# Shortening the hand-over from the projection loop to the decay scan: chunk-decay scratch layout and its store, order of the last projection, gate and head-decay work

A Trainium2 kernel in raw Bass, reviewed for correctness before it was run.

## The reference

~~~python
import numpy as np
import jax
import jax.numpy as jnp
def _softmax(x, axis=-1):
    return jax.nn.softmax(x, axis=axis)
def _gelu(x):
    return jax.nn.gelu(x, approximate=True)
def _silu(x):
    return jax.nn.silu(x)
def _sigmoid(x):
    return jax.nn.sigmoid(x)
def _layernorm(x, axis=-1, eps=1e-05):
    m = jnp.mean(x, axis=axis, keepdims=True)
    v = jnp.var(x, axis=axis, keepdims=True)
    return (x - m) / jnp.sqrt(v + eps)
def _scatter_add(tgt, idx, src, axis=0):
    return tgt.at[idx].add(src)
def _segment_sum(src, seg, n):
    return jax.ops.segment_sum(src, seg, n)
kernel_name = 'mk_audio_tower_d1_tok_audfeat1024_r4_abd26c'
def setup_inputs(seed: int=0):
    np.random.seed(seed)
    _w = jnp.asarray
    def _rec_inputs():
        import jax
        import jax.numpy as jnp
        _rk = jax.random.key(seed)
        x = -0.000125008 + 0.999885 * jax.random.normal(jax.random.fold_in(_rk, 1), (16, 2048, 64), jnp.float32)
        return x
    x = _rec_inputs()
    def _L0_tok_setup():
        import jax, jax.numpy as jnp
        import numpy as np
        PATCH_LEN = 16
        STRIDE = 8
        D_MODEL = 256
        INPUT_DIM = 64
        B, L = (64, 2048)
        PATCH_DIM = INPUT_DIM * PATCH_LEN
        EPS = 1e-05
        def _patchify(x):
            n_patches = (L - PATCH_LEN) // STRIDE + 1
            starts = jnp.arange(n_patches) * STRIDE
            idx = starts[:, None] + jnp.arange(PATCH_LEN)
            patches = x[:, idx, :]
            patches = jnp.transpose(patches, (0, 1, 3, 2))
            return patches.reshape(x.shape[0], n_patches, PATCH_DIM)
        key = jax.random.key(seed)
        k1, k2, k3 = jax.random.split(key, 3)
        x = jax.random.normal(k1, (B, L, INPUT_DIM), dtype=jnp.float32)
        W = jax.random.normal(k2, (PATCH_DIM, D_MODEL), dtype=jnp.float32) / np.sqrt(PATCH_DIM)
        b = jnp.zeros((D_MODEL,), dtype=jnp.float32)
        gamma = jnp.ones((PATCH_DIM,), dtype=jnp.float32)
        beta = jnp.zeros((PATCH_DIM,), dtype=jnp.float32)
        return {'x': x, 'W': W, 'b': b, 'gamma': gamma, 'beta': beta}
    _L0_tok_all = _L0_tok_setup()
    _L0_tok_in = {k: v for k, v in _L0_tok_all.items() if k in ('W', 'b', 'gamma', 'beta')}
    del _L0_tok_all
    def _L0_attn_setup():
        import jax, jax.numpy as jnp
        import numpy as np
        import math
        B, S, D, H, DH = (4, 512, 256, 8, 64)
        SCALE = 1.0 / math.sqrt(DH)
        EPS = 1e-08
        def _xavier(key, shape, gain):
            std = gain * np.sqrt(2.0 / (shape[0] + shape[1]))
            return (jax.random.normal(key, shape, jnp.float32) * std).astype(jnp.float32)
        def _stable_lse(a, b):
            m = jnp.maximum(a, b)
            return m + jnp.log1p(jnp.exp(-jnp.abs(a - b)))
        key = jax.random.key(seed)
        ks = jax.random.split(key, 7)
        return {'x': jax.random.normal(ks[0], (B, S, D), jnp.float32), 'W_q': _xavier(ks[1], (H * DH, D), 0.1), 'W_k': _xavier(ks[2], (H * DH, D), 0.1), 'W_v': _xavier(ks[3], (D, D), 1.0), 'W_alpha_w': jax.random.normal(ks[4], (H * DH, D), jnp.float32) * 0.01, 'W_alpha_b': jnp.ones((H * DH,), jnp.float32), 'W_o': _xavier(ks[5], (D, D), 0.1)}
    _L0_attn_all = _L0_attn_setup()
    _L0_attn_in = {k: v for k, v in _L0_attn_all.items() if k in ('W_q', 'W_k', 'W_v', 'W_alpha_w', 'W_alpha_b', 'W_o')}
    del _L0_attn_all
    def _L0_ffn_setup():
        import jax, jax.numpy as jnp
        import numpy as np
        B, T, E, C, H, G = (2, 512, 8, 256, 512, 16)
        key = jax.random.key(seed)
        ks = jax.random.split(key, 7)
        return {'hidden_states': jax.random.normal(ks[0], (B, T, C), jnp.float32), 'w_red': jax.random.normal(ks[1], (C, G), jnp.float32) * 0.02, 'wg': jax.random.normal(ks[2], (E, G), jnp.float32), 'W1': jax.random.normal(ks[3], (E, C, H), jnp.float32) * 0.02, 'b1': jax.random.normal(ks[4], (E, H), jnp.float32) * 0.02, 'W2': jax.random.normal(ks[5], (E, H, C), jnp.float32) * 0.02, 'b2': jax.random.normal(ks[6], (E, C), jnp.float32) * 0.02}
    _L0_ffn_all = _L0_ffn_setup()
    _L0_ffn_in = {k: v for k, v in _L0_ffn_all.items() if k in ('w_red', 'wg', 'W1', 'b1', 'W2', 'b2')}
    del _L0_ffn_all
    return {'x': x, 'L0_tok_W': _L0_tok_in['W'], 'L0_tok_b': _L0_tok_in['b'], 'L0_tok_gamma': _L0_tok_in['gamma'], 'L0_tok_beta': _L0_tok_in['beta'], 'L0_attn_W_q': _L0_attn_in['W_q'], 'L0_attn_W_k': _L0_attn_in['W_k'], 'L0_attn_W_v': _L0_attn_in['W_v'], 'L0_attn_W_alpha_w': _L0_attn_in['W_alpha_w'], 'L0_attn_W_alpha_b': _L0_attn_in['W_alpha_b'], 'L0_attn_W_o': _L0_attn_in['W_o'], 'L0_ffn_w_red': _L0_ffn_in['w_red'], 'L0_ffn_wg': _L0_ffn_in['wg'], 'L0_ffn_W1': _L0_ffn_in['W1'], 'L0_ffn_b1': _L0_ffn_in['b1'], 'L0_ffn_W2': _L0_ffn_in['W2'], 'L0_ffn_b2': _L0_ffn_in['b2']}
def reference(x, L0_tok_W, L0_tok_b, L0_tok_gamma, L0_tok_beta, L0_attn_W_q, L0_attn_W_k, L0_attn_W_v, L0_attn_W_alpha_w, L0_attn_W_alpha_b, L0_attn_W_o, L0_ffn_w_red, L0_ffn_wg, L0_ffn_W1, L0_ffn_b1, L0_ffn_W2, L0_ffn_b2):
    import jax
    import jax.numpy as jnp
    def _L0_tok_ref(x, W, b, gamma, beta):
        import jax, jax.numpy as jnp
        import numpy as np
        PATCH_LEN = 16
        STRIDE = 8
        D_MODEL = 256
        INPUT_DIM = 64
        B, L = (64, 2048)
        PATCH_DIM = INPUT_DIM * PATCH_LEN
        EPS = 1e-05
        def _patchify(x):
            n_patches = (L - PATCH_LEN) // STRIDE + 1
            starts = jnp.arange(n_patches) * STRIDE
            idx = starts[:, None] + jnp.arange(PATCH_LEN)
            patches = x[:, idx, :]
            patches = jnp.transpose(patches, (0, 1, 3, 2))
            return patches.reshape(x.shape[0], n_patches, PATCH_DIM)
        p = _patchify(x)
        mu = jnp.mean(p, axis=-1, keepdims=True)
        var = jnp.mean(jnp.square(p - mu), axis=-1, keepdims=True)
        p_norm = (p - mu) * jax.lax.rsqrt(var + EPS) * gamma + beta
        return jnp.einsum('bnk,kd->bnd', p_norm, W) + b
    def _L0_attn_ref(x, W_q, W_k, W_v, W_alpha_w, W_alpha_b, W_o):
        import jax, jax.numpy as jnp
        import numpy as np
        import math
        B, S, D, H, DH = (4, 512, 256, 8, 64)
        SCALE = 1.0 / math.sqrt(DH)
        EPS = 1e-08
        def _xavier(key, shape, gain):
            std = gain * np.sqrt(2.0 / (shape[0] + shape[1]))
            return (jax.random.normal(key, shape, jnp.float32) * std).astype(jnp.float32)
        def _stable_lse(a, b):
            m = jnp.maximum(a, b)
            return m + jnp.log1p(jnp.exp(-jnp.abs(a - b)))
        Bx, Sx, _ = x.shape
        q = (x @ W_q.T).reshape(Bx, Sx, H, DH)
        k = (x @ W_k.T).reshape(Bx, Sx, H, DH)
        v = x @ W_v.T
        b = (q * k).sum(-1) * SCALE
        alpha = (x @ W_alpha_w.T + W_alpha_b).reshape(Bx, Sx, H, DH)
        a = -jax.nn.softplus(alpha).sum(-1)
        vs = jnp.sign(v)
        vs = jnp.where(vs == 0, jnp.ones_like(vs), vs)
        vl = jnp.log(jnp.abs(v) + EPS)
        ln0 = b[:, 0]
        nm0 = b[:, 0, :, None] + vl[:, 0, None, :]
        sg0 = jnp.broadcast_to(vs[:, 0, None, :], nm0.shape)
        y0 = (sg0 * jnp.exp(nm0 - ln0[..., None])).sum(-2)
        def step(carry, inp):
            ln, nm, sg = carry
            a_t, b_t, vl_t, vs_t = inp
            ln = _stable_lse(a_t + ln, b_t)
            dec = a_t[..., None] + nm
            new = b_t[..., None] + vl_t[:, None, :]
            m = jnp.maximum(dec, new)
            ssum = sg * jnp.exp(dec - m) + vs_t[:, None, :] * jnp.exp(new - m)
            nsg = jnp.sign(ssum)
            nsg = jnp.where(nsg == 0, jnp.ones_like(nsg), nsg)
            nm = m + jnp.log(jnp.abs(ssum) + EPS)
            y = (nsg * jnp.exp(nm - ln[..., None])).sum(-2)
            return ((ln, nm, nsg), y)
        xs = (jnp.moveaxis(a[:, 1:], 1, 0), jnp.moveaxis(b[:, 1:], 1, 0), jnp.moveaxis(vl[:, 1:], 1, 0), jnp.moveaxis(vs[:, 1:], 1, 0))
        _, ys = jax.lax.scan(step, (ln0, nm0, sg0), xs)
        y = jnp.concatenate([y0[:, None, :], jnp.moveaxis(ys, 0, 1)], axis=1)
        return y @ W_o.T
    def _L0_ffn_ref(hidden_states, w_red, wg, W1, b1, W2, b2):
        import jax, jax.numpy as jnp
        import numpy as np
        B, T, E, C, H, G = (2, 512, 8, 256, 512, 16)
        b, t, c = hidden_states.shape
        x = hidden_states.reshape(-1, c)
        x_red = x @ w_red
        wg_n = wg / jnp.maximum(jnp.linalg.norm(wg, axis=1, keepdims=True), 0.0001)
        logits = x_red @ wg_n.T
        gates = jax.nn.softmax(logits, axis=1)
        scores = jnp.max(gates, axis=1)
        idx = jnp.argmax(gates, axis=1)
        h = jnp.einsum('nc,ech->neh', x, W1) + b1[None]
        h = jnp.take_along_axis(h, idx[:, None, None], axis=1)[:, 0, :]
        h = jax.nn.gelu(h, approximate=False)
        o = jnp.einsum('nh,ehc->nec', h, W2) + b2[None]
        o = jnp.take_along_axis(o, idx[:, None, None], axis=1)[:, 0, :]
        o = o * scores[:, None]
        return o.reshape(b, t, c)
    h = _L0_tok_ref(x, L0_tok_W, L0_tok_b, L0_tok_gamma, L0_tok_beta)
    h = h + _L0_attn_ref(_layernorm(h, axis=-1), L0_attn_W_q, L0_attn_W_k, L0_attn_W_v, L0_attn_W_alpha_w, L0_attn_W_alpha_b, L0_attn_W_o)
    h = h + _L0_ffn_ref(_layernorm(h, axis=-1), L0_ffn_w_red, L0_ffn_wg, L0_ffn_W1, L0_ffn_b1, L0_ffn_W2, L0_ffn_b2)
    return h
_drawn_inputs = setup_inputs
def setup_inputs(seed=0):
    import zlib
    import numpy as np
    out = dict(_drawn_inputs(seed))
    spreads = {'L0_tok_b': (0.0, 0.1),
     'L0_tok_gamma': (1.0, 0.2),
     'L0_tok_beta': (0.0, 0.1),
     'L0_attn_W_alpha_b': (1.0, 0.6)}
    factors = {'L0_attn_W_q': 64.0,
     'L0_attn_W_k': 64.0,
     'L0_ffn_w_red': 5.156,
     'L0_ffn_wg': 5.201,
     'L0_ffn_W1': 5.155,
     'L0_ffn_b1': 8.0,
     'L0_ffn_W2': 5.01,
     'L0_ffn_b2': 8.0,
     'L0_attn_W_alpha_w': 4.801}
    for name, (base, spread) in spreads.items():
        noise = np.random.default_rng([zlib.crc32(name.encode()), seed]).standard_normal(out[name].shape)
        drawn = base * np.exp(spread * noise) if base else spread * noise
        out[name] = jnp.asarray(drawn.astype(out[name].dtype))
    for name, factor in factors.items():
        out[name] = (out[name] * factor).astype(out[name].dtype)
    return out
~~~

## The kernel before

This version passed the check below.

Parts that the change does not touch are left out, as marked.

~~~python
from contextlib import ExitStack
import numpy as np
import concourse.bass as bass
from concourse import mybir
F32 = mybir.dt.float32
F16 = mybir.dt.float16
I32 = mybir.dt.int32
U32 = mybir.dt.uint32
ALU = mybir.AluOpType
ACT = mybir.ActivationFunctionType
AX = mybir.AxisListType.X
P = 128
B, L, DIN = 16, 2048, 64
STRIDE, PATCH = 8, 16
GROUP = STRIDE * DIN
NG = L // STRIDE
NTOK = (L - PATCH) // STRIDE + 1
KG = GROUP // P
KC = 2 * KG
D = 256
DC = D // P
HEADS, DH = 8, 64
HD = HEADS * DH
E, FF = 8, 512
FC = FF // P
TILES = 2 * B
CH = 32
NCH = 2 * P // CH
CT = P // CH
ROWC = D + 2
SLOTS = (B * NTOK + E * (P - 1)) // P
RING = 6
ROUNDS, REST = divmod(SLOTS, RING)
LN_EPS = 1e-5
V_EPS = 1e-8
NEG = -1.0e30
OUT_OF_RANGE = 1 << 20
ROUND = 1.5 * 2 ** 23
WS = 64.0
SPAN = CH + 1
class Steps:
    def __init__(self, engine, sem, per):
        self.engine, self.sem, self.per = engine, sem, per
    def begin(self, n):
        self.base, self.done = n * self.per, 0
    def step(self, instruction):
        instruction.then_inc(self.sem, 1)
        self.done += 1
    def settle(self, hold=lambda engine, value: value):
        self.engine.wait_ge(self.sem, hold(self.engine, self.base + self.done))
    def end(self):
        assert self.done == self.per, (self.done, self.per)
def build(nc, x, tok_W, tok_b, tok_gamma, tok_beta, W_q, W_k, W_v, W_aw, W_ab, W_o,
          w_red, wg, W1, b1, W2, b2, out):
    with ExitStack() as ctx:
        def sb(name, shape, dt=F32):
            return ctx.enter_context(nc.sbuf_tensor(name, shape, dt))
        def sem(name):
            return ctx.enter_context(nc.semaphore(name))
        token_rows = nc.dram_tensor("token_rows", [B, NTOK, ROWC], F32, kind="Internal").ap()
        lam_by_chunk = nc.dram_tensor("lam_by_chunk", [B, NCH, HEADS, SPAN], F32, kind="Internal").ap()
        lam_by_head = nc.dram_tensor("lam_by_head", [B * HEADS, 2 * P], F32, kind="Internal").ap()
        out_rows = out.rearrange("b n d -> (b n) d")
        banks = ctx.enter_context(nc.psum_tensor("banks", [P, 8, 512], F32))
        rows = sb("rows", [P, TILES, ROWC])
        vo = sb("vo", [P, TILES, D])
        w1h = sb("w1h", [P, E * DC, FF], F16)
        w1l = sb("w1l", [P, E * DC, FF], F16)
        w2h = sb("w2h", [P, E * FC, D], F16)
        w2l = sb("w2l", [P, E * FC, D], F16)
        bsum = sb("bsum", [P, 2, B * HEADS])
        asum = sb("asum", [P, 2, B * HEADS])
        wrg = sb("wrg", [P, DC, E])
        ident = sb("ident", [P, P])
        shift = sb("shift", [P, P])
        corner = sb("corner", [P, P])
        ones = sb("ones", [P, P])
        before = sb("before", [P, P])
        chunk_mask = sb("chunk_mask", [P, CT, CH])
        mask4 = sb("mask4", [P, CT, HEADS])
        last_row = sb("last_row", [P, 1])
        decay_in = sb("decay_in", [P, HEADS, SPAN])
        head_state_in = sb("head_state_in", [P, 2 * P])
        one_col = sb("one_col", [P, 1])
        minus_half = sb("minus_half", [P, 1])
        plus_half = sb("plus_half", [E, 1])
        minus_veps = sb("minus_veps", [P, 1])
        colsum = sb("colsum", [P, D])
        tok_bias = sb("tok_bias", [P, D])
        alpha_bias = sb("alpha_bias", [P, HD])
        bias_hl = sb("bias_hl", [2 * E, FF + D], F16)
        minus_low = sb("minus_low", [2 * E, 1])
        pick_expert = sb("pick_expert", [2 * E, E, P], F16)
        early = sb("early", [P, 6272])
        wtok = early[:, 0:2048].rearrange("p (k d) -> p k d", k=KC)
# ... lines 96 to 129 left out
        for name, cols in (("bT", 256), ("aT", 256), ("m", 257), ("ea", 256), ("eb", 256), ("r", 257), ("lam", 256)):
            late[name] = proj[:, at:at + cols]
            at += cols
        lam_slots = proj[:, at:at + NCH * SPAN].rearrange("p (c s) -> p c s", c=NCH)
        lam_tile = early[:, 0:4 * HEADS * SPAN].rearrange("p (k f) -> p k f", k=4)
        lam_head = early[:, 4 * HEADS * SPAN:4 * HEADS * SPAN + 2 * P]
        resp = sb("resp", [P, HEADS + 1, SPAN])
        wsum = sb("wsum", [P, 2, CH])
        wbd = sb("wbd", [P, 4, P])
# ... lines 139 to 201 left out
        names = """consts consts2 const_steps_p wload wraw_ready misc_in tok_w_in wsplit_hi wsplit_lo
# ... lines 203 to 207 left out
            w_in w_hi w_lo
            ba_ready gate_steps gate_exp gate_args lam_done lam_slots_done lam_out
            lam_in_0 lam_in_1 lam_in_2 lam_in_3 lam_used wsum_ready ends_ready es_ready l_ready l_copied out_ready h2_done h2_steps var2_ready rstd2_ready
            xn2_ready t2_ready t2_evac lg_ready lg_copied lg_turned lg_done lam_head_in q_done
# ... lines 212 to 224 left out
        def _(sp_):
            for m, w in enumerate((W_q, W_k, W_aw)):
                sp_.dma_start(raw[:, 4 * m:4 * m + 4, :], w.rearrange("(o p) c -> p o c", p=P)).then_inc(s["wraw_ready"], 16)
            sp_.dma_start(raw[:, 12:14, :], W_v.rearrange("(o p) c -> p o c", p=P)).then_inc(s["wraw_ready"], 16)
            sp_.dma_start(raw[:, 14:16, :], W_o.rearrange("(o p) c -> p o c", p=P)).then_inc(s["wraw_ready"], 16)
            def load_x(b):
                if not (isinstance(b, int) and b == 0):
                    sp_.wait_ge(s["xt_ready"], 2 * b)
                    sp_.wait_ge(s["gst_done"], b)
                sp_.dma_start(xg, x[b].rearrange("(j g r) c -> g j (r c)", j=2, r=STRIDE)).then_inc(s["x_in"], 16)
            def load_expert_part(n):
                if not (isinstance(n, int) and n == 0):
                    sp_.wait_ge(s["w_lo"], 2 * n)
                sp_.dma_start(stage1[:], W1.rearrange("e (c p) f -> (e c) p f", p=P)[n]).then_inc(s["w_in"], 16)
                sp_.dma_start(stage2[:].rearrange("p (q d) -> p q d", q=2),
                              W2.rearrange("e (n q p) d -> (e n) p q d", q=2, p=P)[n]).then_inc(s["w_in"], 16)
            for t2 in range(2):
                half = slice(DIN * t2, DIN * t2 + DIN)
                sp_.dma_start(wtok[half], tok_W.rearrange("(d k t) o -> t d k o", k=KC, t=2)[t2]).then_inc(s["tok_w_in"], 16)
                sp_.dma_start(gam_raw[half, :], tok_gamma.rearrange("(d t) -> d t", t=PATCH)).then_inc(s["tok_w_in"], 16)
                sp_.dma_start(bet_raw[half, :], tok_beta.rearrange("(d t) -> d t", t=PATCH)).then_inc(s["tok_w_in"], 16)
            sp_.dma_start(tok_b_wide[:], tok_b.partition_broadcast(P)).then_inc(s["misc_in"], 16)
            sp_.dma_start(alpha_bias[:], W_ab.partition_broadcast(P)).then_inc(s["misc_in"], 16)
            sp_.dma_start(wred_sb[:], w_red.rearrange("(c p) g -> p c g", p=P)).then_inc(s["misc_in"], 16)
            sp_.dma_start(wg_sb[:], wg).then_inc(s["misc_in"], 16)
            for half in range(2):
                two = slice(E * half, E * half + E)
                sp_.dma_start(bias_in[two, 0:FF], b1).then_inc(s["misc_in"], 16)
                sp_.dma_start(bias_in[two, FF:FF + D], b2).then_inc(s["misc_in"], 16)
            load_x(0)
            load_expert_part(0)
            load_x(1)
            load_x(2)
            with sp_.Fori(3, B) as b:
                load_expert_part(b - 2)
                load_x(b)
            load_expert_part(B - 2)
            load_expert_part(B - 1)
            sp_.wait_ge(s["lam_done"], 1)
            sp_.dma_start(lam_by_head, late["lam"]).then_inc(s["lam_out"], 16)
            sp_.wait_ge(s["lam_slots_done"], 1)
            for c in range(0, NCH, 2):
                sp_.dma_start(lam_by_chunk[:, c], lam_slots[:, c, :]).then_inc(s["lam_out"], 16)
            sp_.wait_ge(s["lam_out"], 16 * (1 + NCH))
            def load_tile_decays(p, k, first=False):
                if not first:
                    sp_.wait_ge(s["lam_used"], 4 * p + k - 3)
                sp_.dma_start(lam_tile[:, k, :], lam_by_chunk[2 * p + k // 2, CT * (k % 2):CT * (k % 2) + CT]
                              .rearrange("c h s -> c (h s)").unsqueeze(1).to_broadcast([CT, CH, HEADS * SPAN])
                              ).then_inc(s[f"lam_in_{k}"], 16)
            def load_head_decays(p, first=False):
                if not first:
                    sp_.wait_ge(s["q_done"], p)
                for half in range(2):
                    sp_.dma_start(lam_head[64 * half:64 * half + 64, :],
                                  lam_by_head.rearrange("(b h) t -> b h t", h=HEADS)[2 * p + half]
                                  .unsqueeze(0).to_broadcast([NCH, HEADS, 2 * P])).then_inc(s["lam_head_in"], 16)
            for k in range(4):
                load_tile_decays(0, k, True)
            load_head_decays(0, True)
            with sp_.Fori(1, TILES // 4) as p:
                for k in range(4):
                    load_tile_decays(p, k)
                load_head_decays(p)
        @block.tensor
        def _(pe):
            mm, tr = nc.tensor.matmul, nc.tensor.transpose
            pe.wait_ge(s["consts"], 1)
            pe.wait_ge(s["wraw_ready"], 80)
            for m in range(3):
                for c in range(DC):
                    for o in range(4):
                        last = tr(bank(2 * m + c)[:, o * P:o * P + P], raw[:, 4 * m + o, c * P:c * P + P], ident[:])
                    last.then_inc(s["wload"], 1)
            for m in range(2):
                for c in range(DC):
                    for o in range(2):
                        last = tr(bank(6 + m)[:, c * D + o * P:c * D + o * P + P], raw[:, 12 + 2 * m + o, c * P:c * P + P], ident[:])
                last.then_inc(s["wload"], 1)
            pe.wait_ge(s["beta_wide_ready"], 1)
            pe.wait_ge(s["wsplit_lo"], 2)
            for k in range(KC):
# ... lines 307 to 377 left out
            def project_v(b, first=False):
# ... lines 379 to 384 left out
                last.then_inc(s["vt_ready"], 1)
            def project_out(b):
                pe.wait_ge(s["vl_done"], b + 1)
                pe.wait_ge(s["q_copied"], 2 * b + 2)
                for j in range(2):
                    last = three(bank(4)[:, j * D:j * D + D],
                                 [(vT_h[:, c, j * P:j * P + P], vT_l[:, c, j * P:j * P + P], wo_h[:, c, :], wo_l[:, c, :])
                                  for c in range(DC)])
                last.then_inc(s["vo_ready"], 1)
            def step(b, first=False, ahead=2):
                if ahead >= 1:
                    tokenise(b + 1, 0)
                    if first:
                        transpose_xn(b)
                    tokenise(b + 1, 1)
                if not first:
                    project_out(b - 1)
                project(b, 0, first)
                if ahead >= 2:
                    transpose_x(b + 2, 0)
                project(b, 1, first)
                if ahead >= 2:
                    transpose_x(b + 2, 1)
                project_v(b, first)
                if ahead >= 1:
                    transpose_xn(b + 1)
            transpose_x(0, 0)
            transpose_x(0, 1)
            column_sums()
            transpose_router()
            tokenise(0, 0)
            multiply_router()
            tokenise(0, 1)
            transpose_x(1, 0)
            transpose_x(1, 1)
            step(0, first=True)
            with pe.Fori(1, B - 2) as b:
                step(b)
            step(B - 2, ahead=1)
            step(B - 1, ahead=0)
            project_out(B - 1)
            pe.wait_ge(s["sp_done"], TILES)
            pe.wait_ge(s["xt_evac"], TILES)
            pe.wait_ge(s["xlo_done"], B)
            for k, src in enumerate((bsum, asum)):
                for j in range(2):
                    last = tr(banks[:, k, j * P:j * P + P], src[:, j, :], ident[:])
            last.then_inc(s["ba_ready"], 1)
            def chunk_end(p, k):
                pe.wait_ge(s["ends_ready"], apart(pe, 4 * p + k + 1))
                if k == 0 and not (isinstance(p, int) and p == 0):
                    pe.wait_ge(s["l_copied"], p)
                last = mm(bank(4, D), ends[:, k, :], vo[:, 4 * p + k, :], start=(k == 0), stop=(k == 3))
                if k == 3:
                    last.then_inc(s["l_ready"], 1)
            def mix(p, k):
                t = 4 * p + k
                b2_, j = k // 2, k % 2
                if not (isinstance(p, int) and t < 2):
                    pe.wait_ge(s["h2_done"], t - 1)
                pe.wait_ge(s["es_ready"], t + 1)
                mm(bank(2 + k % 2, D), wbd[:, k, :], vo[:, t, :], start=True, stop=False)
                if k == 0:
                    pe.wait_ge(s["q_done"], p + 1)
                    pe.wait_ge(s["l_copied"], p + 1)
                mm(bank(2 + k % 2, D), qst[64 * b2_:64 * b2_ + 64, j * P:j * P + P], lst[64 * b2_:64 * b2_ + 64, :],
                   start=False, stop=True).then_inc(s["out_ready"], 1)
            def transpose_xn2(t, w):
                pe.wait_ge(s["xn2_ready"], t + 1)
                if not (isinstance(t, int) and t == 0):
                    pe.wait_ge(s["t2_evac"], t)
                for c in range(DC):
                    last = tr(bank(6)[:, c * P:c * P + P], xn2[:, w, c * P:c * P + P], ident[:])
                last.then_inc(s["t2_ready"], 1)
            def logits(t, w):
                pe.wait_ge(s["t2_evac"], t + 1)
                for c in range(DC):
                    last = mm(banks[0:E, 0, 0:P], wrg[:, c, :], xT2[:, w, c * P:c * P + P], start=(c == 0), stop=(c == DC - 1))
                last.then_inc(s["lg_ready"], 1)
            def turn_logits(t):
                pe.wait_ge(s["lg_copied"], apart(pe, t + 1))
                tr(banks[:, 1, 0:E], lgT, ident[0:E, 0:E]).then_inc(s["lg_turned"], 1)
            def pair(p, ahead=True):
# ... lines 468 to 570 left out
        def _(act):
# ... lines 572 to 624 left out
                act.wait_ge(s["w_in"], 32 * n + 32)
                af(w1h[:, n, :], stage1[:], ACT.Copy).then_inc(s["w_hi"], 1)
                af(w2h[:, bass.ds(2 * n, 2), :].rearrange("p q d -> p (q d)"), stage2[:], ACT.Copy).then_inc(s["w_hi"], 1)
            def step(b, first=False, ahead=2):
                if not first:
                    split_v(b - 1)
                    keep_vo(b - 1)
                copy_q(b, 0, first)
                log_part(b, 0, first)
                if ahead >= 2:
                    keep_xT(b + 2, 0)
                copy_q(b, 1)
                if ahead >= 2:
                    keep_xT(b + 2, 1)
                log_part(b, 1)
                split_expert(b)
                if ahead >= 1:
                    split_xn(b + 1)
            for j in range(2):
                keep_xT(0, j)
            for j in range(2):
                keep_xT(1, j)
            split_xn(0)
            step(0, first=True)
            with act.Fori(1, B - 2) as b:
                step(b)
            step(B - 2, ahead=1)
            step(B - 1, ahead=0)
            split_v(B - 1)
            keep_vo(B - 1)
            act.wait_ge(s["gate_args"], 1)
            af(late["ea"], late["ea"], ACT.Exp).then_inc(s["gate_exp"], 1)
            act.wait_ge(s["gate_args"], 2)
            af(late["eb"], late["eb"], ACT.Exp).then_inc(s["gate_exp"], 1)
            act.wait_ge(s["lam_slots_done"], 1)
            for c in range(1, NCH, 2):
                act.dma_start(lam_by_chunk[:, c], lam_slots[:, c, :]).then_inc(s["lam_out"], 16)
            def keep_ends(p):
                act.wait_ge(s["l_ready"], p + 1)
                if not (isinstance(p, int) and p == 0):
                    act.wait_ge(s["out_ready"], 4 * p)
                af(lst[:], bank(4, D), ACT.Copy).then_inc(s["l_copied"], 1)
            def keep_xT2(t, w):
                act.wait_ge(s["t2_ready"], t + 1)
                if not (isinstance(t, int) and t < 2):
                    act.wait_ge(s["lg_ready"], t - 1)
                af(xT2[:, w, :], bank(6, D), ACT.Copy).then_inc(s["t2_evac"], 1)
            def keep_logits(t):
                act.wait_ge(s["lg_ready"], t + 1)
                af(lgT, banks[0:E, 0, 0:P], ACT.Copy).then_inc(s["lg_copied"], 1)
            def collect_logits(t):
                act.wait_ge(s["lg_turned"], t + 1)
                af(lg[:, bass.ds(t, 1), :].rearrange("p a e -> p (a e)"), banks[:, 1, 0:E], ACT.Copy).then_inc(s["lg_done"], 1)
            def store_rows(b, j):
                act.wait_ge(s["row_done"], 2 * b + j + 1)
                n = min(P, NTOK - j * P)
                act.dma_start(token_rows[b, j * P:j * P + n], rows[0:n, bass.ds(2 * b + j, 1), :].rearrange("p a b -> p (a b)")
                              ).then_inc(s["table_in"], 16)
            keep_ends(0)
            for k in range(2, 4):
                if k == 3:
                    keep_logits(0)
                keep_xT2(k - 2, k % 2)
                store_rows(0, k % 2)
            with act.Fori(1, TILES // 4) as p:
                keep_ends(p)
                for k in range(4):
                    collect_logits(4 * p + k - 4)
                    keep_logits(4 * p + k - 3)
                    keep_xT2(4 * p + k - 2, k % 2)
                    store_rows(2 * p - 1 if k < 2 else 2 * p, k % 2)
# ... lines 696 to 735 left out
        def _(dve):
            tt, ts, stt = nc.vector.tensor_tensor, nc.vector.tensor_scalar, nc.vector.scalar_tensor_tensor
            copy, reduce, scan = nc.vector.tensor_copy, nc.vector.tensor_reduce, nc.vector.tensor_tensor_scan
            def wide(ap, shape):
                return ap.unsqueeze(2).to_broadcast(shape)
            def repeated(ap, shape):
                return ap.unsqueeze(1).to_broadcast(shape)
            def weights_lo(n, dst):
                dve.wait_ge(s["wsplit_hi"], n + 1)
# ... lines 745 to 842 left out
            def gate_b_products(b, j):
# ... lines 844 to 846 left out
                stt(qk, bank(5), DH ** -0.5 / (WS * WS), q_sb, ALU.mult, ALU.mult).then_inc(s["qk_done"], 1)
            def gate_b(b, j):
                dve.wait_ge(s["qk_done"], 2 * b + j + 1)
                reduce(bsum[:, j, bass.ds(b * HEADS, HEADS)], qk.rearrange("p (h d) -> p h d", h=HEADS), AX, ALU.add)
            def alpha(b, j, first=False):
                t = 2 * b + j
# ... lines 853 to 862 left out
            def gate_a_sum(b, j):
                ssteps.settle()
                ssteps.end()
                reduce(asum[:, j, bass.ds(b * HEADS, HEADS)], al.rearrange("p (h d) -> p h d", h=HEADS), AX,
                       ALU.add).then_inc(s["sp_done"], 1)
            flat_u = u[:].rearrange("p c t -> p (c t)")
# ... lines 869 to 884 left out
            def step(b, first=False, ahead=2):
                if not first:
                    split_v(b - 1)
                nothing = lambda: None
                old = (lambda: gate_b(b - 1, 1), lambda: gate_a_terms(b - 1, 1), lambda: gate_a_sum(b - 1, 1))
                if first:
                    old = (nothing,) * 3
                new = (lambda: alpha(b, 0, first), lambda: gate_b_products(b, 0))
                if ahead >= 1:
                    normalise(b + 1, 0, (old[0], nothing, old[1]))
                    normalise(b + 1, 1, (old[2], new[0], new[1]))
                else:
                    for work in old + new:
                        work()
                if ahead >= 2:
                    group_stats(b + 2)
                gate_b(b, 0)
                gate_a_terms(b, 0)
                gate_a_sum(b, 0)
                alpha(b, 1)
                gate_b_products(b, 1)
                guard_v(b)
                if ahead >= 1:
                    split_xn(b + 1)
            group_stats(0)
            prologue_rest()
            normalise(0, 0)
            normalise(0, 1)
            group_stats(1)
            split_xn(0)
            step(0, first=True)
            with dve.Fori(1, B - 2) as b:
                step(b)
            step(B - 2, ahead=1)
            step(B - 1, ahead=0)
            gate_a_terms(B - 1, 1)
            gate_a_sum(B - 1, 1)
            gate_b(B - 1, 1)
            split_v(B - 1)
            T = 2 * P
            gate = Steps(dve, s["gate_steps"], 10)
            gate.begin(0)
            dve.wait_ge(s["ba_ready"], 1)
            dve.wait_ge(s["tok_done"], TILES)
            dve.wait_ge(s["al_ready"], TILES)
            gate.step(copy(late["bT"], bank(0, T)))
            gate.step(ts(late["aT"], bank(1, T), -1.0, None, ALU.mult))
            gate.step(nc.vector.memset(late["m"][:, 0:1], NEG))
            gate.step(nc.vector.memset(late["r"][:, 0:1], 0.0))
            gate.step(nc.vector.memset(lam_slots[:, :, 0:1], 0.0))
            gate.settle()
            gate.step(scan(late["m"][:, 1:T + 1], late["aT"], late["bT"], NEG, ALU.add, ALU.max))
            gate.settle()
            gate.step(tt(late["ea"], late["aT"], late["m"][:, 0:T], ALU.add))
            gate.settle()
            tt(late["ea"], late["ea"], late["m"][:, 1:T + 1], ALU.subtract).then_inc(s["gate_args"], 1)
            tt(late["eb"], late["bT"], late["m"][:, 1:T + 1], ALU.subtract).then_inc(s["gate_args"], 1)
            dve.wait_ge(s["gate_exp"], 2)
            gate.step(scan(late["r"][:, 1:T + 1], late["ea"], late["eb"], 0.0, ALU.mult, ALU.add))
            gate.settle()
            gate.step(nc.vector.reciprocal(late["bT"], late["r"][:, 1:T + 1]))
            gate.step(tt(late["ea"], late["ea"], late["r"][:, 0:T], ALU.mult))
            gate.settle()
            gate.end()
            tt(late["lam"], late["ea"], late["bT"], ALU.mult).then_inc(s["lam_done"], 1)
            tt(lam_slots[:, :, 1:SPAN], late["ea"].rearrange("p (c s) -> p c s", c=NCH),
               late["bT"].rearrange("p (c s) -> p c s", c=NCH), ALU.mult).then_inc(s["lam_slots_done"], 1)
            hsteps = Steps(dve, s["h2_steps"], 3)
            class Chunk:
                def __init__(self, p, k):
                    self.p, self.k, self.t = p, k, 4 * p + k
                    self.first = isinstance(p, int) and p == 0
                def scan(self):
                    if not (isinstance(self.t, int) and self.t == 0):
                        dve.wait_ge(s["ends_ready"], self.t)
                    dve.wait_ge(s[f"lam_in_{self.k}"], 16 * self.p + 16)
                    scan(resp[:, 0:HEADS, :].rearrange("p h s -> p (h s)"), decay_in[:].rearrange("p h s -> p (h s)"),
                         lam_tile[:, self.k, :], 0.0, ALU.add, ALU.mult).then_inc(s["lam_used"], 1)
                def sum_heads(self):
                    dve.wait_ge(s["lam_used"], self.t + 1)
                    if not (isinstance(self.t, int) and self.t < 2):
                        dve.wait_ge(s["es_ready"], self.t - 1)
                    reduce(wsum[:, self.k % 2], resp[:, :, 1:SPAN].rearrange("p h s -> p s h"), AX,
                           ALU.add).then_inc(s["wsum_ready"], 1)
                def keep_ends(self):
                    k = self.k
                    col = 64 * (k // 2) + CH * (k % 2)
                    end = resp[:, 0:HEADS, CH:SPAN].rearrange("p h s -> p (h s)")
                    stt(ends[:, k, col:col + CH].rearrange("p (c h) -> p c h", c=CT), repeated(end, [P, CT, HEADS]),
                        last_row[:], mask4[:], ALU.add, ALU.mult).then_inc(s["ends_ready"], 1)
                def spread(self):
                    dve.wait_ge(s["wsum_ready"], self.t + 1)
                    tt(wbd[:, self.k, :].rearrange("p (c s) -> p c s", c=CT), repeated(wsum[:, self.k % 2], [P, CT, CH]),
                       chunk_mask[:], ALU.mult).then_inc(s["es_ready"], 1)
            def head_decays(p):
                dve.wait_ge(s["lam_head_in"], 32 * p + 32)
                scan(qst[:], head_state_in[:], lam_head, 0.0, ALU.add, ALU.mult).then_inc(s["q_done"], 1)
# ... lines 982 to 990 left out
            def slot(p, k, left):
                t = 4 * p + k
                coming = Chunk(p + 1, k + 1) if k < 3 else Chunk(p + 2, 0)
                if left < 5:
                    coming = None
                hsteps.begin(t)
                row = rows[:, bass.ds(t, 1), :].rearrange("p a b -> p (a b)")
                stats = sm[:, 2 * (k % 2):2 * (k % 2) + 2]
                mean, rstd = stats[:, 0:1], stats[:, 1:2]
                if coming:
                    coming.scan()
                dve.wait_ge(s["out_ready"], t + 1)
                tt(row[:, 0:D], bank(2 + k % 2, D), row[:, 0:D], ALU.add).then_inc(s["h2_done"], 1)
                if left >= 4 and k == 3:
                    head_decays(p + 1)
                if not (isinstance(p, int) and t == 0):
                    normalise2(t - 1, (k + 1) % 2)
                if coming:
                    coming.sum_heads()
                dve.wait_ge(s["h2_done"], apart(dve, t + 1))
                hsteps.step(nc.vector.bn_stats(lst6[:], row[:, 0:D]))
                if coming:
                    coming.keep_ends()
                hsteps.settle(apart)
                hsteps.step(nc.vector.bn_aggr(stats, lst6[:]))
                if left >= 4:
                    Chunk(p + 1, k).spread()
                hsteps.settle()
                hsteps.step(ts(rstd, rstd, LN_EPS, None, ALU.add))
                hsteps.end()
            def pair(p, left=TILES):
                for k in range(4):
                    slot(p, k, left - k)
            dve.wait_ge(s["consts2"], 1)
            head_decays(0)
            for t in range(5):
                chunk = Chunk(t // 4, t % 4)
                chunk.scan()
                chunk.sum_heads()
                if t == 4:
                    dve.wait_ge(s["l_ready"], 1)
                chunk.keep_ends()
                if t < 4:
                    chunk.spread()
            pair(0)
            with dve.Fori(1, 6) as p:
                pair(p)
            pair(6, left=7)
            pair(7, left=3)
            normalise2(TILES - 1, 1)
            T8 = [P, TILES, E]
            r = Steps(dve, s["r_steps"], 45)
            r.begin(0)
            dve.wait_ge(s["lg_done"], TILES)
            r.step(nc.vector.memset(zer, 0.0))
            r.settle()
            r.step(reduce(mx, lg, AX, ALU.max))
            r.settle()
            tt(t8, lg, wide(mx, T8), ALU.subtract).then_inc(s["r_args"], 1)
            r.step(tt(oh, lg, wide(mx, T8), ALU.is_ge))
            r.settle()
            r.step(tt(oh, oh, repeated(rank_w[:], T8), ALU.mult))
            r.settle()
            r.step(reduce(mw, oh, AX, ALU.max))
            r.settle()
            r.step(tt(oh, repeated(rank_w[:], T8), wide(mw, T8), ALU.is_equal))
            r.settle()
            tt(oh, oh, wide(valid[:], T8), ALU.mult).then_inc(s["oh_ready"], 1)
            dve.wait_ge(s["r_exp"], 1)
            r.step(reduce(sumexp, t8, AX, ALU.add))
            r.settle()
            r.step(nc.vector.reciprocal(score, sumexp))
            r.settle()
            r.step(copy(score_parts[:, 0], score))
            r.settle()
            r.step(tt(score_parts[:, 1], score, score_parts[:, 0], ALU.subtract))
            dve.wait_ge(s["counts"], 1)
            r.step(copy(tot.rearrange("p t e -> p (t e)"), bank(1, TILES * E)))
            r.settle()
# ... lines 1070 to 1101 left out
            TS = [P, TILES, SLOTS]
# ... lines 1103 to 1182 left out
        def _(pool):
# ... lines 1184 to 1186 left out
            made.begin(0)
            def clear(ap, value=0.0):
                made.step(g.memset(ap, value))
            def select(ap, pattern, base, cm, op, fill):
                made.settle()
                made.step(g.affine_select(out=ap, in_=ap, pattern=pattern, compare_op=op, fill=fill, base=base,
                                          channel_multiplier=cm))
            NE, GE = ALU.not_equal, ALU.is_ge
            for ap in (ident, shift, corner):
                clear(ap[:])
            select(ident[:], [[-1, P]], 0, 1, NE, 1.0)
            select(shift[:], [[-1, P]], -1, 1, NE, 1.0)
            for ap in (ones, one_col):
                clear(ap[:], 1.0)
            clear(minus_half[:], -0.5)
            clear(plus_half[:], 0.5)
# ... lines 1203 to 1208 left out
            ptt(wg_norm[:, 1:2], wg_norm[:, 0:1], plus_half[:], ALU.pow).then_inc(s["router_root"], 1)
            for ap in (chunk_mask, mask4, last_row, decay_in, resp, pad_pos,
                       head_state_in, wsum, pick_expert, ends):
                clear(ap[:])
            for ap in (before, valid):
                clear(ap[:], 1.0)
            for e in range(E):
                clear(rank_w[:, e:e + 1], float(E - e))
            select(before[:], [[1, P]], -1, -1, GE, 0.0)
            for half in range(2):
                select(pick_expert[:], [[-1, E], [0, P]], -E * half, 1, NE, 1.0)
            for q in range(CT):
                quad = slice(CH * q, CH * q + CH)
                clear(chunk_mask[quad, q, :], 1.0)
                clear(mask4[quad, q, :], 1.0)
                select(last_row[quad, :], [[0, 1]], -(CH - 1), 1, NE, 1.0)
                select(decay_in[quad], [[0, HEADS], [-1, SPAN]], 1, 1, NE, -1.0)
                select(decay_in[quad], [[0, HEADS], [-1, SPAN]], 2, 1, NE, 1.0)
                select(resp[quad, HEADS, :], [[-1, SPAN]], 1, 1, NE, float(HEADS))
            made.settle()
            for q in range(2):
                half = head_state_in[64 * q:64 * q + 64, CH::CH]
                clear(half, 1.0)
                select(half, [[-HEADS, NCH - 1]], 0, 1, GE, 0.0)
                select(half, [[HEADS, NCH - 1]], HEADS - 1, -1, GE, 0.0)
            select(valid[:], [[0, B], [1, 2]], -P, 1, NE, 0.0)
            select(pad_pos[:], [[0, B], [1, 2]], -P, 1, NE, float(OUT_OF_RANGE))
# ... lines 1236 to 1279 left out
            TS = [P, TILES, SLOTS]
# ... lines 1281 to 1283 left out
            def load(w, ids):
                pool.indirect_dma_start(xr[:, w, :], None, token_rows.rearrange("b n c -> (b n) c"),
                                        bass.IndirectOffsetOnAxis(ap=ids.bitcast(U32), axis=0),
                                        bounds_check=B * NTOK - 1, oob_is_err=False).then_inc(s[f"row_in_{w}"], 16)
            def store(i, w):
                pool.wait_ge(s["y_done"], apart(pool, i + 1))
                pool.indirect_dma_start(out_rows, bass.IndirectOffsetOnAxis(ap=ring_ids[:, w, 0:1].bitcast(U32), axis=0),
                                        yo[:, w, :], None, bounds_check=B * NTOK - 1,
                                        oob_is_err=False).then_inc(s[f"y_out_{w}"], 16)
# ... lines 1293 to 1306 left out
def kernel(x, L0_tok_W, L0_tok_b, L0_tok_gamma, L0_tok_beta, L0_attn_W_q, L0_attn_W_k, L0_attn_W_v,
# ... lines 1308 to 1317 left out
    for name, value in given.items():
        a = np.ascontiguousarray(value)
        arrays["in_" + name] = a
        args.append(nc.dram_tensor("in_" + name, a.shape, mybir.dt.from_np(a.dtype), kind="ExternalInput").ap())
    args.append(nc.dram_tensor("out", (B, NTOK, D), F32, kind="ExternalOutput").ap())
# ... lines 1323 to 1325 left out
~~~

## The change

The stretch between the per-batch loop and the chunked scan is a serial chain, and the change shortens it. The chunk decays go to DRAM chunk-major, so one DMA from the SP queue replaces eight spread over SP and ACT. PE turns `bsum` and `asum` before the last output projection, with the vector engine finishing `bsum` ahead of `asum` so that `sp_done` covers both. The first head-decay scan moves behind the first four chunk scans, because only `mix` needs its result.

~~~diff
--- before.py
+++ after.py
@@ -57,9 +57,9 @@
             return ctx.enter_context(nc.sbuf_tensor(name, shape, dt))
         def sem(name):
             return ctx.enter_context(nc.semaphore(name))
         token_rows = nc.dram_tensor("token_rows", [B, NTOK, ROWC], F32, kind="Internal").ap()
-        lam_by_chunk = nc.dram_tensor("lam_by_chunk", [B, NCH, HEADS, SPAN], F32, kind="Internal").ap()
+        lam_by_chunk = nc.dram_tensor("lam_by_chunk", [NCH, B, HEADS, SPAN], F32, kind="Internal").ap()
         lam_by_head = nc.dram_tensor("lam_by_head", [B * HEADS, 2 * P], F32, kind="Internal").ap()
         out_rows = out.rearrange("b n d -> (b n) d")
         banks = ctx.enter_context(nc.psum_tensor("banks", [P, 8, 512], F32))
         rows = sb("rows", [P, TILES, ROWC])
@@ -262,15 +262,14 @@
             load_expert_part(B - 1)
             sp_.wait_ge(s["lam_done"], 1)
             sp_.dma_start(lam_by_head, late["lam"]).then_inc(s["lam_out"], 16)
             sp_.wait_ge(s["lam_slots_done"], 1)
-            for c in range(0, NCH, 2):
-                sp_.dma_start(lam_by_chunk[:, c], lam_slots[:, c, :]).then_inc(s["lam_out"], 16)
-            sp_.wait_ge(s["lam_out"], 16 * (1 + NCH))
+            sp_.dma_start(lam_by_chunk.rearrange("c b h s -> (b h) c s"), lam_slots).then_inc(s["lam_out"], 16)
+            sp_.wait_ge(s["lam_out"], 32)
             def load_tile_decays(p, k, first=False):
                 if not first:
                     sp_.wait_ge(s["lam_used"], 4 * p + k - 3)
-                sp_.dma_start(lam_tile[:, k, :], lam_by_chunk[2 * p + k // 2, CT * (k % 2):CT * (k % 2) + CT]
+                sp_.dma_start(lam_tile[:, k, :], lam_by_chunk[CT * (k % 2):CT * (k % 2) + CT, 2 * p + k // 2]
                               .rearrange("c h s -> c (h s)").unsqueeze(1).to_broadcast([CT, CH, HEADS * SPAN])
                               ).then_inc(s[f"lam_in_{k}"], 16)
             def load_head_decays(p, first=False):
                 if not first:
@@ -421,16 +420,16 @@
             with pe.Fori(1, B - 2) as b:
                 step(b)
             step(B - 2, ahead=1)
             step(B - 1, ahead=0)
-            project_out(B - 1)
             pe.wait_ge(s["sp_done"], TILES)
             pe.wait_ge(s["xt_evac"], TILES)
             pe.wait_ge(s["xlo_done"], B)
             for k, src in enumerate((bsum, asum)):
                 for j in range(2):
                     last = tr(banks[:, k, j * P:j * P + P], src[:, j, :], ident[:])
             last.then_inc(s["ba_ready"], 1)
+            project_out(B - 1)
             def chunk_end(p, k):
                 pe.wait_ge(s["ends_ready"], apart(pe, 4 * p + k + 1))
                 if k == 0 and not (isinstance(p, int) and p == 0):
                     pe.wait_ge(s["l_copied"], p)
@@ -655,11 +654,8 @@
             act.wait_ge(s["gate_args"], 1)
             af(late["ea"], late["ea"], ACT.Exp).then_inc(s["gate_exp"], 1)
             act.wait_ge(s["gate_args"], 2)
             af(late["eb"], late["eb"], ACT.Exp).then_inc(s["gate_exp"], 1)
-            act.wait_ge(s["lam_slots_done"], 1)
-            for c in range(1, NCH, 2):
-                act.dma_start(lam_by_chunk[:, c], lam_slots[:, c, :]).then_inc(s["lam_out"], 16)
             def keep_ends(p):
                 act.wait_ge(s["l_ready"], p + 1)
                 if not (isinstance(p, int) and p == 0):
                     act.wait_ge(s["out_ready"], 4 * p)
@@ -916,11 +912,11 @@
             with dve.Fori(1, B - 2) as b:
                 step(b)
             step(B - 2, ahead=1)
             step(B - 1, ahead=0)
+            gate_b(B - 1, 1)
             gate_a_terms(B - 1, 1)
             gate_a_sum(B - 1, 1)
-            gate_b(B - 1, 1)
             split_v(B - 1)
             T = 2 * P
             gate = Steps(dve, s["gate_steps"], 10)
             gate.begin(0)
@@ -1021,9 +1017,8 @@
             def pair(p, left=TILES):
                 for k in range(4):
                     slot(p, k, left - k)
             dve.wait_ge(s["consts2"], 1)
-            head_decays(0)
             for t in range(5):
                 chunk = Chunk(t // 4, t % 4)
                 chunk.scan()
                 chunk.sum_heads()
@@ -1031,8 +1026,10 @@
                     dve.wait_ge(s["l_ready"], 1)
                 chunk.keep_ends()
                 if t < 4:
                     chunk.spread()
+                if t == 3:
+                    head_decays(0)
             pair(0)
             with dve.Fori(1, 6) as p:
                 pair(p)
             pair(6, left=7)
~~~

## The check

The check is the build for the chip, then a run in the instruction-level simulator with its race detector on. The run must end, and the outputs must be finite and agree with the reference within bounds. The ways it can end:

A. it passes
B. a data race: two accesses to the same memory (SBUF, PSUM or DRAM) that nothing orders, a PSUM bank conflict among them
C. a semaphore race: a wait that different increments can meet, or an increment or clear that is not ordered with a wait and can change what the wait sees
D. deadlock or hang: instructions wait on each other for ever, whether the build finds the cycle, the simulator stops, or the run times out
E. NaN or inf turns up in an output or on the way
F. wrong values: finite, but they differ from the reference by more than the check allows
G. a read of memory that was never written or still holds another tile's data, or an access out of bounds
H. the build refuses the kernel: no space, an operand or instruction that the hardware rules do not allow, or a check of the builder such as low-precision accumulation
I. the chip stops the program with an error

## The review, before the run

**1. `project_out(B - 1)` after `ba_ready` (least trusted).**
- `ba_ready` used to imply that PE had finished reading `vT_h`, `vT_l`, `wo_h` and `wo_l`. It no longer does.
- DVE then writes views of `proj`: `bT`, `aT`, `m`, `ea`, `eb`, column 0 of `r`, and `lam_slots[:, :, 0:1]`. All of these come before `dve.wait_ge(s["gate_exp"], 2)`.
- After that wait the order is restored. ACT runs `keep_vo(B - 1)`, which needs the output of `project_out(B - 1)`, before the two exponentials.
- The only possible race is therefore those early writes landing on `wo_*` or `vT_*`. The late views span 5·256 + 2·257 + 264 = 2058 columns of `proj`, and the layout of `proj` is not shown.
- DVE names the readers it guards against: `tok_done` and `al_ready`, both at TILES. The wait for `al_ready` points to q/k/alpha weights under the late views, with nothing of the output projection there. This is evidence, not proof.

**2. PSUM under the earlier transposes.**
- They write banks 0 and 1. PE still waits for `xt_evac` = TILES and `xlo_done` = B, which fits banks 0 and 1 holding the x and xn transposes.
- The dropped cover is `vl_done` ≥ B and `q_copied` ≥ 2B. It would matter only if v or q sat in bank 0 or 1.
- `project_out` uses bank 4 and waits for `q_copied`; `qk` reads bank 5. v likely does not share the xn bank: `transpose_xn(b + 1)` directly follows `project_v(b)`.
- Bank 4 is reused by `chunk_end(0, 0)`. That waits for `ends_ready`, which follows `gate_exp` and so `keep_vo(B - 1)`. Safe.

**3. `bsum` before its transpose.**
- `gate_b` increments nothing. Previously the later `split_v` increment covered it through `vl_done`.
- Now `gate_b(B - 1, 1)` precedes `gate_a_sum(B - 1, 1)`, whose reduce raises `sp_done` to 32. PE waits for TILES = 32.
- This is the same reliance on in-order completion as before; the Trainium skill's PSUM page calls the vector queue strict FIFO.
- The new order also matches the steady loop (`gate_b`, `gate_a_terms`, `gate_a_sum`), so sharing among `qk`, `al` and temporaries is already exercised.

**4. Deadlock round the hand-over.**
- The transposes need `sp_done`, `xt_evac` and `xlo_done`, none of which depends on the last `project_out`.
- `project_out(B - 1)` needs `split_v(B - 1)`, which DVE issues before it waits for `ba_ready`.
- ACT reaches the exponentials after `keep_vo(B - 1)`, which PE can now feed. There is no cycle.

**5. Chunk decay store.**
- The destination `"c b h s -> (b h) c s"` has steps 33 over 128 rows, 4224 over 8 chunks and 1 over 33. b steps 264 = 8·33, so `(b h)` merges.
- The source `lam_slots` is [128, 8, 33], with partition b·8 + h from the transposed `bsum`. The shapes agree.
- The reader `lam_by_chunk[CT * (k % 2):..., 2 * p + k // 2]` yields [4, 8, 33], and h and s still merge. The largest batch index is 2·7 + 1 = 15. Partition order c·32 + row is unchanged.

**6. `lam_out`.** Two DMAs give 32 in total and the wait is for 32, so no partial mix of increments can satisfy it. Dropping ACT's issue removes no needed order: ACT next waits for `l_ready`, which follows `ends_ready`, `lam_in_k` and SP's `lam_out` wait.

**7. `head_decays(0)` after chunk 3.**
- It waits for `lam_head_in` = 32 from the first two loads. The next pair waits for `q_done` ≥ 1, so `lam_head` is not overwritten early.
- SP queues all four tile loads for p = 1 before that wait; they need `lam_used` 1 to 4. Chunk 4's scan therefore has its data.
- `l_ready` needs `ends_ready`, not `q_done`. `mix(0, 0)` waits for `q_done` and `l_copied`, and both arrive.

**8. Numerics and uninitialised data.** The arithmetic is unchanged. Every element of `lam_by_chunk` is written: column 0 by the memset, columns 1 to 32 by the product.

Chances: A 80%, B 11%, C 1%, D 2%, E 1%, F 2%, G 1%, H 1%, I 1%.
Forecast: A.

## The result

The version passed the check.

## An earlier try

An earlier version of this change failed with a data race:

~~~text
RaceCondition: Single-core race (core 0)
READ(bsum) without proper synchronization with prior op WRITE(bsum) which is DVE instruction #664, but this READ is only synchronized with DVE instructions through #663.
Prior Instruction I-3946 : DVE TensorReduce wait:S[qk_done]>=32 out=[dt.float32@bsum_set+248:[[256, 128], [1, 8]]] in=[dt.float32@early_set+4612:[[6272, 128], [64, 8], [1, 64]]] op=AluOpType.add axis=AxisListType.X 
Current Instruction I-707 :  PE Matmult out=[dt.float32@banks_set+128:[[4096, 128], [1, 128]]] in=[dt.float32@ident_set:[[128, 128], [1, 128]], dt.float32@bsum_set+128:[[256, 128], [1, 128]]] start_tensor_calc=True stop_tensor_calc=True is_transpose=True tile_size=(128, 128) tile_position=(0, 0) 
~~~

From that version to this one:

~~~diff
--- before.py
+++ after.py
@@ -907,21 +907,21 @@
             normalise(0, 0)
             normalise(0, 1)
             group_stats(1)
             split_xn(0)
             step(0, first=True)
             with dve.Fori(1, B - 2) as b:
                 step(b)
             step(B - 2, ahead=1)
             step(B - 1, ahead=0)
+            gate_b(B - 1, 1)
             gate_a_terms(B - 1, 1)
             gate_a_sum(B - 1, 1)
-            gate_b(B - 1, 1)
             split_v(B - 1)
             T = 2 * P
             gate = Steps(dve, s["gate_steps"], 10)
             gate.begin(0)
             dve.wait_ge(s["ba_ready"], 1)
             dve.wait_ge(s["tok_done"], TILES)
             dve.wait_ge(s["al_ready"], TILES)
             gate.step(copy(late["bT"], bank(0, T)))
             gate.step(ts(late["aT"], bank(1, T), -1.0, None, ALU.mult))
~~~

## Which parts matter

Each of these was run through the same check:

- the change without its part at lines 61 to 61 (from `lam_by_chunk = nc.dram_tensor("lam_by_chunk", [B, NCH, HEADS, SPAN], F`) of the kernel before: was refused by the build ("IndexError: For AP AP { tensor: Py(0x7fea03117060), offset: Int(0), ap: BoxedI64Pairs([[2112, 16], [264, 8], [33, 8], [1, 33]]), const_val: None, runtime_checks: RuntimeChecks(None), dep_tracking_offset: None }, index RuntimeValue(val=BinaryOp(left=RuntimeValue(val=RegisterHandles(handles=(RegisterHandle(name="SP_SP___fori_124_i_snap_127", engine=SP),)), min_val=1, max_val=7, guaranteed_mod_val=0, out_of_modulus=1), right=RuntimeValue(val=2, min_val=2, max_val=2, guaranteed_mod_val=0, out_of_modulus=2), op=mult), min_val=2, max_val=14, guaranteed_mod_val")
- the change without its part at lines 266 to 272 (from `for c in range(0, NCH, 2):`) of the kernel before: was refused by the build ("AssertionError: in_.size() = 4224, out.size() = 2112 in_.shape = (128, 33), out.shape = (8, 8, 33) /   line 1321, in kernel: build(nc, *args) /   line 224, in build: @block.sync")
- the change without its part at lines 433 to 661 (from `def chunk_end(p, k):`) of the kernel before: was refused by the build ("AssertionError: in_.size() = 4224, out.size() = 2112 in_.shape = (128, 33), out.shape = (8, 8, 33) /   line 1322, in kernel: build(nc, *args) /   line 568, in build: @block.scalar")

## Why

**The order of `bsum` (decided by the earlier try).** In the kernel before, PE ran `project_out(B - 1)`, which waits for `vl_done`, before the transposes. The review names DVE's later `split_v` as the cover for `bsum` through that semaphore. Moving `project_out(B - 1)` behind the transposes takes the cover away, and `gate_b`'s reduce has no `then_inc` of its own.

The earlier try moved `project_out` but kept DVE's order `gate_a_terms`, `gate_a_sum`, `gate_b`. The last `sp_done` increment then came before the last write to `bsum`. The tool named this: the read "is only synchronized with DVE instructions through #663", while the write is #664.

The operands fix the call. `qk_done` >= 32 is 2·15 + 1 + 1, and offset 248 is 128 + 15·8. The writer is therefore `gate_b(15, 1)`, and the reader is the transpose of `bsum[:, 1, :]`.

In this version `gate_b(B - 1, 1)` comes first. The reduce in `gate_a_sum(B - 1, 1)` raises `sp_done` to 16 + 15 + 1 = 32. `pe.wait_ge(s["sp_done"], TILES)` then covers both sums.

**`project_out(B - 1)` beside the gate's first writes.** Once `ba_ready` is up, DVE writes `bT`, `aT`, `m`, `ea`, `eb` and the first columns of `r` and `lam_slots` while PE may still read `vT_*` and `wo_*`. From `gate_exp` on there is order again, because ACT runs `keep_vo(B - 1)` before both exponentials. For the writes before that, the race detector stayed silent. The lines that would say whether these views overlap are left out, so the pass is the evidence and the reason stays open.

**Banks.** The transposes write banks 0 and 1 behind `xt_evac` and `xlo_done`, and no conflict was reported. Bank 4 passes from `project_out(B - 1)` to `chunk_end` through `keep_vo`, `gate_exp`, `lam_done`, `lam_out`, `lam_in_0` and `ends_ready`.

**The chunk-decay store.** Three edits must agree: the declaration, the store together with the reader's index, and the removal of ACT's store. Each run without one of them was refused by the build. With the old declaration, the index 2p reaches 14 on an axis of 8. With an old store, 4224 elements meet 2112. These refusals show that the parts belong together; they say nothing about ordering. The third run also took out the inserted `project_out(B - 1)`, but it stopped at the shape.

The pairing of elements is right as well. Partition b·8 + h goes to `(b h)` with step 33, which merges because the b step is 264 = 8·33. The values agreed with the reference.

**`lam_out`.** Two DMAs give 32 and the wait is for 32, so both scratch tensors have landed. Leaving 16·(1 + 8) = 144 would have stopped SP for ever (not run).

**`head_decays(0)` after chunk 3.** In SP's code the four tile loads of p = 1 come before the wait for `q_done` >= 1, and they need `lam_used` 1 to 4. Chunk 4 therefore gets its data. If SP loaded head decays first and DVE ran `head_decays(0)` only after chunk 4, SP would wait for `q_done` while DVE's chunk 4 scan waited for `lam_in_0` (not run).

**Not settled.** No run left out the new place of `head_decays(0)` alone, or kept the old place of `project_out` with the rest of the change. Nothing shown measures whether the chain became shorter.

## On a chip

The hand-over of `bsum` rests on a later vector instruction's increment also covering the earlier reduce; the earlier try's message shows that the simulator counts a prefix of DVE instructions this way, and the Trainium skill's PSUM page calls the vector queue strict FIFO with increments fired on completion, but no chip run is shown. How the single scattered store, with runs of 33 floats, compares in time with the eight it replaces is not shown either.

## The review in hindsight

The forecast was right. The deciding step is item 3: it saw that "`gate_b` increments nothing", named the lost cover ("Previously the later `split_v` increment covered it through `vl_done`"), and then tied the new order to `sp_done` = 32. The earlier try failed at exactly this place when DVE's order was still the old one, so the one moved line in DVE's tail, `gate_b(B - 1, 1)`, removes the race that the move on PE had opened.

The review gave its least trust to another consequence of the same move, the late views in `proj` beside `wo_*` and `vT_*`. It marked its argument there as "evidence, not proof", which is fair while the layout is left out; the run found no race there.

Items 5 and 6 were worked with numbers. The refused builds agree with item 5 on the shapes: the old forms fail on an axis of 8 and on 4224 against 2112 elements.

## What to carry to other kernels

When a block of work moves past a reader, list every wait inside the block and ask which writes it covered by program order, not only the data it names. A write without an increment of its own needs cover from elsewhere, here an increment on a later instruction of the same compute engine, so find that increment and check that the writer stands before it in code order. An increment on a trailing nop with no wait or drain before it does not give that cover, and a later DMA's increment need not cover an earlier DMA. A pass in the steady loop does not cover the tail, where the same calls may stand in another order. When a scratch tensor's layout changes, check its declaration, every store and every reader together.
